# A change to a kernel

A Trainium2 kernel in Tile for eight cores. Each change is traced through the code before it is run; then its result is given, and at the end why.

## The inputs

From the reference program:

~~~python
kernel_name = 'mk_seq_postln_d1_jaxref_r4_40f791'
~~~

The reference program's inputs, by name, type and shape, before any split over the cores:

~~~text
L0_attn_hidden_states: bfloat16 [16, 512, 256]
L0_attn_Wq: bfloat16 [256, 256]
L0_attn_bq: bfloat16 [256]
L0_attn_Wk: bfloat16 [256, 256]
L0_attn_bk: bfloat16 [256]
L0_attn_Wv: bfloat16 [256, 256]
L0_attn_bv: bfloat16 [256]
L0_attn_Wo: bfloat16 [256, 256]
L0_attn_bo: bfloat16 [256]
L0_ffn_w_gate: bfloat16 [704, 256]
L0_ffn_w_up: bfloat16 [704, 256]
L0_ffn_w_down: bfloat16 [256, 704]
~~~

## The kernel

This version passes the check below.

~~~python
import numpy as np
import ml_dtypes
import concourse.bass as bass
from concourse import mybir
from concourse.masks import make_identity
from concourse.libnrt import (
    PhysicalAddress,
    get_dma_mask_from_physical,
    logical_to_physical_core_id,
)
ALU = mybir.AluOpType
AX = mybir.AxisListType
AF = mybir.ActivationFunctionType
ET = mybir.EngineType
F32 = mybir.dt.float32
BF = mybir.dt.bfloat16
F16 = mybir.dt.float16
U16 = mybir.dt.uint16
GROUPS = [list(range(8))]
EPS = 1e-6
LN_EPS = 1e-5
Y2 = 2.0**14
WSH = 544
NT = 8
KD = (128, 128, 96)
def input_shard_spec():
    return {"L0_attn_hidden_states": (("core_a", "core_b", "hbm"), None, None)}
def _to_rank0(arm):
    base = arm.logical - arm.logical % 8
    me = logical_to_physical_core_id(arm.logical, arm.node_id_4)
    to = logical_to_physical_core_id(base, arm.node_id_4)
    return PhysicalAddress.from_phys(to, node_id=arm.node_id_4), get_dma_mask_from_physical(me, to)
def kernel(tc, ins, outs):
    nc = tc.nc
    x_d = ins["L0_attn_hidden_states"]
    out_d = outs[0]
    V, G, A, PE = nc.vector, nc.gpsimd, nc.scalar, nc.tensor
    with (
        tc.sbuf_pool(name="const", bufs=1) as cp,
        tc.sbuf_pool(name="work", bufs=2) as wp,
        tc.psum_pool(name="big", bufs=4) as bigp,
        tc.psum_pool(name="tr", bufs=2) as trp,
        tc.psum_pool(name="acc", bufs=2) as accp,
    ):
        hid = np.arange(128)
        cst_np = ((hid % 8)[:, None] == (hid % 8)[None, :]).astype(np.float32)
        cst_dram = nc.inline_tensor(cst_np.astype(ml_dtypes.bfloat16), name="cst_tab")
        xin = cp.tile([128, 2, 4, 256], BF, name="xin")
        bmask = cp.tile([128, 128], BF, name="bmask")
        idt = cp.tile([128, 128], BF, name="idt")
        wqkv = cp.tile([128, 2, 768], BF, name="wqkv")
        wo = cp.tile([128, 2, 256], BF, name="wo")
        brow = cp.tile([128, 1024], BF, name="brow")
        gu = cp.tile([88, 2, 256], BF, name="gu")
        wd = cp.tile([64, 352], BF, name="wd")
        ones = cp.tile([128, 128], BF, name="ones")
        mhalf = cp.tile([128, 2], F32, name="mhalf")
        ident = idt[:]
        wsh = cp.tile([128, WSH], BF, name="wsh")
        wall = cp.tile([128, 8, WSH], BF, name="wall")
        hqTs = [cp.tile([128, 768], BF, name=f"hqT{k}") for k in range(3)]
        hqTz = cp.tile([128, 256], BF, name="hqTz")
        with tc.manual_schedule(engines={ET.PE, ET.Activation, ET.DVE, ET.Pool, ET.SP}):
            nc.sync.dma_start(out=xin[:, 0, 0], in_=x_d[0].rearrange("(p t) d -> p t d", t=4)[:, 0])
            warm = cp.tile([128, 512], BF, name="warm")
            V.memset(brow[:], 0.0)
            V.memset(warm[:], 0.0)
            def load_b(eng, n):
                i = ("bq", "bk", "bv", "bo").index(n)
                eng.dma_start(out=brow[0:1, 256 * i : 256 * i + 256], in_=ins["L0_attn_" + n][:].unsqueeze(0))
            load_b(G, "bk")
            make_identity(nc, ident)
            load_b(G, "bv")
            load_b(nc.sync, "bq")
            V.memset(ones[:], 0.0)
            V.memset(ones[0:1, :], 1.0)
            epsb = cp.tile([128, 3], F32, name="epsb")
            V.memset(epsb[:, 0:1], EPS * EPS)
            V.memset(epsb[:, 1:2], EPS)
            V.memset(epsb[:, 2:3], LN_EPS)
            def load_w(eng, i, n):
                eng.dma_start(
                    out=wqkv[:, :, 256 * i : 256 * i + 256],
                    in_=ins["L0_attn_" + n][:, :].rearrange("(c p) n -> p c n", p=128),
                )
            load_w(A, 0, "Wq")
            load_w(A, 1, "Wk")
            nc.sync.dma_start(out=xin[:, 0, 1:4], in_=x_d[0].rearrange("(p t) d -> p t d", t=4)[:, 1:4])
            A.preload_act_table_set("natural_log_exp_and_others")
            pid = nc.sync.partition_id()
            for g, n in enumerate(("w_gate", "w_up")):
                s3 = ins["L0_ffn_" + n][:, :].rearrange("(b r j) d -> r b (j d)", j=2, r=8)
                nc.sync.dma_start(out=gu[:, g, :], in_=s3[bass.ds(pid, 1)].squeeze(0).rearrange("b (j d) -> b j d", j=2))
            load_b(G, "bo")
            load_w(A, 2, "Wv")
            A.dma_start(out=bmask[:], in_=cst_dram[:, :])
            s3 = ins["L0_ffn_w_down"][:, :].rearrange("(b r j) i -> r b (j i)", j=2, r=8)
            nc.sync.dma_start(out=wd[:], in_=s3[bass.ds(pid, 1)].squeeze(0).rearrange("b (k i) -> b k i", k=4))
            nc.sync.dma_start(out=xin[:, 1], in_=x_d[1].rearrange("(p t) d -> p t d", t=4))
            for c in range(2):
                nc.sync.dma_start(
                    out=wo[:, c],
                    in_=ins["L0_attn_Wo"][128 * c : 128 * c + 128, :].rearrange("(h e) n -> e h n", e=16),
                )
            def heat(n, hp):
                for _ in range(n):
                    PE.matmul(hp, lhsT=warm[:, 0:128], rhs=warm[:], start=True, stop=True)
            hp0 = accp.tile([128, 512], F32, name="accps")
            heat(5, hp0[:])
            G.memset(mhalf[:], -0.5)
            G.memset(wsh[96:128, 480:544], 0.0)
            G.memset(hqTz[96:128, :], 0.0)
            for t in hqTs:
                G.memset(t[96:128, 512:768], 0.0)
        class QW:
            def __init__(self, w, P, nb, nm):
                self.P, self.nb = P, nb
                self.w3 = w.rearrange("p (b j) -> p b j", j=16)
                self.m = cp.tile([P, nb], F32, name=nm + "m")
                self.s = cp.tile([P, nb], F32, name=nm + "s")
                self.inv = cp.tile([P, nb], F32, name=nm + "i")
                self.y = cp.tile([P, nb * 16], F16, name=nm + "y")
                self.z = cp.tile([P, nb * 16], U16, name=nm + "z")
            def head(self):
                yield V.tensor_reduce(out=self.m[:], in_=self.w3, axis=AX.X, op=ALU.max, apply_absolute_value=True)
                yield V.tensor_scalar(
                    out=self.s[:], in0=self.m[:], scalar1=Y2 / 6.0, scalar2=1e-12 * Y2, op0=ALU.mult, op1=ALU.max
                )
                yield V.reciprocal(out=self.inv[:], in_=self.s[:])
            def scale(self):
                G.tensor_tensor(
                    out=self.y[:].rearrange("p (b j) -> p b j", j=16),
                    in0=self.w3,
                    in1=self.inv[:].unsqueeze(2).broadcast_to([self.P, self.nb, 16]),
                    op=ALU.mult,
                )
            def grid(self):
                yield V.tensor_scalar(out=self.z[:], in0=self.y[:].bitcast(U16), scalar1=255, scalar2=None, op0=ALU.add)
                yield V.tensor_scalar(out=self.z[:], in0=self.z[:], scalar1=0xFE00, scalar2=None, op0=ALU.bitwise_and)
            def back(self, b0, b1, out):
                yield V.tensor_tensor(
                    out=out,
                    in0=self.z[:].bitcast(F16).rearrange("p (b j) -> p b j", j=16)[:, b0:b1],
                    in1=self.s[:, b0:b1].unsqueeze(2).broadcast_to([self.P, b1 - b0, 16]),
                    op=ALU.mult,
                )
        guq = cp.tile([88, 2, 256], BF, name="guq")
        wdq = cp.tile([64, 352], BF, name="wdq")
        qg = QW(gu[:].rearrange("p g d -> p (g d)"), 88, 32, "qg")
        qd = QW(wd[:], 64, 22, "qd")
        def w_back():
            for g in range(2):
                yield from qg.back(16 * g, 16 * g + 16, guq[:, g].rearrange("p (j b) -> p b j", j=16))
        def w_tail():
            yield from qd.grid()
            yield from qd.back(0, 22, wdq[:].rearrange("p (j b) -> p b j", j=16))
        def weights_c():
            tp = trp.tile([128, 1024], BF, name="trps")
            for g in range(2):
                for c in range(2):
                    PE.transpose(
                        out=tp[:, 88 * (2 * g + c) : 88 * (2 * g + c) + 88],
                        in_=guq[:, g, 128 * c : 128 * c + 128],
                        identity=ident[0:88, 0:88],
                    )
            for c in range(3):
                k = KD[c]
                PE.transpose(
                    out=tp[0:k, 352 + 64 * c : 416 + 64 * c],
                    in_=wdq[:, 128 * c : 128 * c + k],
                    identity=ident[0:64, 0:64],
                )
            A.copy(out=wsh[:, 0:480], in_=tp[:, 0:480])
            A.copy(out=wsh[0:96, 480:544], in_=tp[0:96, 480:544])
        def weights_d(cc):
            inc = cc.remote_dma_broadcast_einops(wall[:], wsh[:], remote_sem=cc.sems[-1], repeat="R p f -> S p R f")
            cc.wait_inc(cc.sems[-1], inc, acquire=[wall[:]])
        def ln_stats(mvs, k, src):
            st = wp.tile([128, 6], F32, name="lnst", bufs=4)
            yield V.bn_stats(out=st[:], in_=src)
            yield V.bn_aggr(out=mvs[:, k], in_=st[:])
        def ln_pow(mvs, n):
            rs = wp.tile([128, 3, 2], F32, name="lnrs", bufs=6)
            G.tensor_scalar(out=rs[:, 1, 0:n], in0=mvs[:, 0:n, 1], scalar1=LN_EPS, scalar2=None, op0=ALU.add)
            G.tensor_tensor(out=rs[:, 0, 0:n], in0=rs[:, 1, 0:n], in1=mhalf[:, 0:n], op=ALU.pow)
            return rs
        def ln_exp(mvs, n):
            rs = wp.tile([128, 3, 2], F32, name="lnrs", bufs=6)
            A.activation(out=rs[:, 1, 0:n], in_=mvs[:, 0:n, 1], func=AF.Ln, bias=epsb[:, 2:3])
            A.activation(out=rs[:, 0, 0:n], in_=rs[:, 1, 0:n], func=AF.Exp, scale=-0.5)
            return rs
        def ln_bias(mvs, rs, n):
            yield V.scalar_tensor_tensor(
                out=rs[:, 2, 0:n], in0=mvs[:, 0:n, 0], scalar=-1.0, in1=rs[:, 0, 0:n], op0=ALU.mult, op1=ALU.mult
            )
        x1p = cp.tile([128, NT, 256], BF, name="x1p")
        xq = cp.tile([128, NT, 256], BF, name="xq")
        CH = ((0, 2), (2, 3), (3, 4), (4, 5), (5, 6), (6, 7), (7, 8))
        recvs = [cp.tile([128, 8, 256 * (hi - lo)], BF, name=f"recv{lo}") for lo, hi in CH]
        osb = cp.tile([128, NT, 256], BF, name="osb")
        qT = cp.tile([128, NT, 2, 128], BF, name="qT")
        pex = cp.tile([128, NT, 512], BF, name="pex")
        vts = cp.tile([128, NT, 256], BF, name="vts")
        sm2 = cp.tile([128, 64], F32, name="sm2")
        S = [dict() for _ in range(NT)]
        PR = [dict() for _ in range(4)]
        def perm(ap):
            return ap.rearrange("p (c h e) -> p c e h", h=8, e=16)
        def a_xT(i):
            tpx = trp.tile([128, 1024], BF, name="trps")
            for c in range(2):
                PE.transpose(
                    out=tpx[:, 128 * c : 128 * c + 128],
                    in_=xin[:, i // 4, i % 4, 128 * c : 128 * c + 128],
                    identity=ident,
                )
            S[i]["tpx"] = tpx
        def a_xTc(i):
            xT = wp.tile([128, 256], BF, name="xT", bufs=3)
            A.copy(out=xT[:], in_=S[i]["tpx"][:, 0:256])
            S[i]["xT"] = xT
        def a_qkv(i):
            xT = S[i]["xT"]
            qk = bigp.tile([128, 512], F32, name="bigps")
            vp = bigp.tile([128, 512], F32, name="bigps")
            heat(2 if i >= 3 else 0, qk[:])
            for ps, lo, n in ((qk, 0, 512), (vp, 512, 256)):
                o = ps[:, 0:n]
                for c in range(2):
                    PE.matmul(
                        o,
                        lhsT=xT[:, 128 * c : 128 * c + 128],
                        rhs=perm(wqkv[:, c, lo : lo + n]),
                        start=c == 0,
                        stop=False,
                    )
                PE.matmul(o, lhsT=ones[:], rhs=perm(brow[:, lo : lo + n]), start=False, stop=True)
            S[i]["qk"], S[i]["vp"] = qk, vp
        def a_ve(i):
            ve = wp.tile([128, 256], BF, name="vev", bufs=4)
            A.copy(out=ve[:], in_=S[i]["vp"][:, 0:256])
            S[i]["ve"] = ve
        def a_max(i):
            qk = S[i]["qk"]
            m = wp.tile([128, 32], F32, name="mx", bufs=3)
            yield V.tensor_reduce(
                out=m[:].rearrange("p (g h) -> p g h", h=8),
                in_=qk[:].rearrange("p (g e h) -> p g h e", e=16, h=8),
                axis=AX.X,
                op=ALU.max,
            )
            d = wp.tile([128, 512], BF, name="dsub", bufs=3)
            S[i]["d"] = d
            yield V.tensor_tensor(
                out=d[:].rearrange("p (g e h) -> p g e h", e=16, h=8),
                in0=qk[:].rearrange("p (g e h) -> p g e h", e=16, h=8),
                in1=m[:].rearrange("p (g h) -> p g h", h=8).unsqueeze(2).broadcast_to([128, 4, 16, 8]),
                op=ALU.subtract,
            )
        def a_exp(i):
            A.activation(out=pex[:, i], in_=S[i]["d"][:], func=AF.Exp)
        def a_sumk(i):
            if i < NT - 2:
                sm = wp.tile([128, 32], F32, name="sm", bufs=4)
                S[i]["sm"] = sm[:, 0:16], sm[:, 16:32]
            else:
                o = 16 * (i - NT + 2)
                S[i]["sm"] = sm2[:, o : o + 16], sm2[:, 32 + o : 48 + o]
            yield V.tensor_reduce(
                out=S[i]["sm"][1].rearrange("p (g h) -> p g h", h=8),
                in_=pex[:, i, 256:512].rearrange("p (g e h) -> p g h e", e=16, h=8),
                axis=AX.X,
                op=ALU.add,
            )
        def a_sumq(i):
            cur, w = pex[:, i, 0:256].rearrange("p (g e h) -> p g e h", e=16, h=8), 8
            while w >= 1:
                if w > 1:
                    t = wp.tile([128, 2, w, 8], F32, name=f"sum{w}", bufs=2)
                    o = t[:]
                else:
                    o = S[i]["sm"][0].rearrange("p (g o h) -> p g o h", o=1, h=8)
                yield G.tensor_tensor(out=o, in0=cur[:, :, 0:w], in1=cur[:, :, w : 2 * w], op=ALU.add)
                cur, w = t, w // 2
        def rb(r):
            return r.rearrange("p (c h) -> p c h", h=8).unsqueeze(2).broadcast_to([128, 2, 16, 8])
        def ln_rec(sq, sk, lg, r, n):
            A.activation(out=lg[:, 0:n], in_=sq, func=AF.Ln, bias=epsb[:, 0:1], scale=1.0 + EPS)
            A.activation(out=lg[:, n : 2 * n], in_=sk, func=AF.Ln, bias=epsb[:, 1:2])
            A.activation(out=r[:], in_=lg[:], func=AF.Exp, scale=-1.0)
        def a_ln_exp(i):
            lg = wp.tile([128, 32], F32, name="lg", bufs=3)
            r = wp.tile([128, 32], BF, name="rsm", bufs=3)
            ln_rec(*S[i]["sm"], lg, r, 16)
            S[i]["r"] = r[:, 0:16], r[:, 16:32]
        def a_ln_exp2():
            lg = cp.tile([128, 64], F32, name="lg2")
            r = cp.tile([128, 64], BF, name="rsm2")
            ln_rec(sm2[:, 0:32], sm2[:, 32:64], lg, r, 32)
            S[6]["r"] = r[:, 0:16], r[:, 32:48]
            S[7]["r"] = r[:, 16:32], r[:, 48:64]
        def a_vt(i):
            yield V.tensor_tensor(
                out=vts[:, i].rearrange("p (c e h) -> p c e h", e=16, h=8),
                in0=S[i]["ve"][:].rearrange("p (c e h) -> p c e h", e=16, h=8),
                in1=rb(S[i]["r"][1]),
                op=ALU.mult,
            )
        def a_qn(i):
            qn = wp.tile([128, 256], BF, name="qn", bufs=4)
            S[i]["qn"] = qn
            yield G.tensor_tensor(
                out=qn[:].rearrange("p (c e h) -> p c e h", e=16, h=8),
                in0=pex[:, i, 0:256].rearrange("p (c e h) -> p c e h", e=16, h=8),
                in1=rb(S[i]["r"][0]),
                op=ALU.mult,
            )
        def a_qT(i):
            tpq = trp.tile([128, 1024], BF, name="trps")
            for c in range(2):
                PE.transpose(
                    out=tpq[:, 128 * c : 128 * c + 128], in_=S[i]["qn"][:, 128 * c : 128 * c + 128], identity=ident
                )
            S[i]["tpq"] = tpq
        def a_qTc(i):
            A.copy(out=qT[:, i].rearrange("p c n -> p (c n)"), in_=S[i]["tpq"][:, 0:256])
        TM = {}
        def a_qT2(i):
            tpq = trp.tile([128, 1024], BF, name="trps")
            for k in range(4):
                PE.transpose(
                    out=tpq[:, 128 * k : 128 * k + 128],
                    in_=S[i + k // 2]["qn"][:, 128 * (k % 2) : 128 * (k % 2) + 128],
                    identity=ident,
                )
            S[i]["tpq"] = tpq
        def a_qT2c(i, copy):
            copy(out=qT[:, i : i + 2].rearrange("p t c n -> p (t c n)"), in_=S[i]["tpq"][:, 0:512])
        def b_S(b):
            sps = accp.tile([128, 512], F32, name="accps")
            for c in range(2):
                for t in range(4):
                    i = 4 * b + t
                    PE.matmul(
                        sps[:, 128 * c : 128 * c + 128],
                        lhsT=vts[:, i, 128 * c : 128 * c + 128],
                        rhs=pex[:, i, 256 + 128 * c : 384 + 128 * c],
                        start=t == 0,
                        stop=t == 3,
                    )
            TM[b] = sps
        def b_mask(b):
            sps = TM[b]
            st = wp.tile([128, 2, 128], BF, name="stT")
            TM[b] = st
            yield V.tensor_tensor(
                out=st[:],
                in0=sps[:, 0:256].rearrange("p (c n) -> p c n", c=2),
                in1=bmask[:].unsqueeze(1).broadcast_to([128, 2, 128]),
                op=ALU.mult,
            )
        def b_T(b):
            st = TM[b]
            tps = accp.tile([128, 512], F32, name="accps")
            for c in range(2):
                PE.matmul(tps[:, 256 * c : 256 * c + 256], lhsT=st[:, c], rhs=wo[:, c], start=True, stop=True)
            TM[b] = tps
        def b_Tc(b, copy):
            T = wp.tile([128, 2, 256], BF, name="Tm")
            copy(out=T[:].rearrange("p c n -> p (c n)"), in_=TM[b][:])
            TM[b] = T
        def a_x1(pr):
            xp = accp.tile([128, 512], F32, name="accps")
            PR[pr]["xp"] = xp
            for k in range(2):
                i = 2 * pr + k
                T = TM[i // 4]
                o = xp[:, 256 * k : 256 * k + 256]
                PE.matmul(o, lhsT=ident, rhs=xin[:, i // 4, i % 4], start=True, stop=False)
                PE.matmul(o, lhsT=ones[:], rhs=brow[:, 768:1024], start=False, stop=False)
                for c in range(2):
                    PE.matmul(o, lhsT=qT[:, i, c], rhs=T[:, c], start=False, stop=c == 1)
        def a_bn(pr):
            mvs = wp.tile([128, 2, 2], F32, name="lnmv", bufs=4)
            PR[pr]["mv"] = mvs
            g = [ln_stats(mvs, k, PR[pr]["xp"][:, 256 * k : 256 * k + 256]) for k in range(2)]
            for _ in range(2):
                for k in range(2):
                    next(g[k])
                    yield
        def a_rs(pr):
            PR[pr]["rs"] = (ln_exp if pr < 2 else ln_pow)(PR[pr]["mv"], 2)
        def a_nb(pr):
            yield from ln_bias(PR[pr]["mv"], PR[pr]["rs"], 2)
        def a_ln(pr):
            rs = PR[pr]["rs"]
            for k in range(2):
                A.activation(
                    out=x1p[:, 2 * pr + k].rearrange("p (j b) -> p b j", j=16),
                    in_=PR[pr]["xp"][:, 256 * k : 256 * k + 256].rearrange("p (b j) -> p b j", j=16),
                    func=AF.Identity,
                    bias=rs[:, 2, k : k + 1],
                    scale=rs[:, 0, k : k + 1],
                )
        def a_quant(pr):
            xs4 = x1p[:, 2 * pr : 2 * pr + 2].rearrange("p t (j b) -> p t j b", j=16)
            m = wp.tile([128, 32], F32, name="xm")
            yield V.tensor_reduce(
                out=m[:].rearrange("p (t b) -> p t b", t=2),
                in_=x1p[:, 2 * pr : 2 * pr + 2].rearrange("p t (j b) -> p t b j", j=16),
                axis=AX.X,
                op=ALU.max,
                apply_absolute_value=True,
            )
            s = wp.tile([128, 32], BF, name="xs")
            inv = wp.tile([128, 32], BF, name="xi")
            yield V.tensor_scalar(out=s[:], in0=m[:], scalar1=Y2 / 6.0, scalar2=1e-12 * Y2, op0=ALU.mult, op1=ALU.max)
            with nc.allow_low_precision("bf16 scale"):
                rcp = V.reciprocal(out=inv[:], in_=s[:])
            yield rcp
            y = wp.tile([128, 2, 256], F16, name="xy")
            z = wp.tile([128, 2, 256], U16, name="xz")
            def bc(a):
                return a[:].rearrange("p (t b) -> p t b", t=2).unsqueeze(2).broadcast_to([128, 2, 16, 16])
            yield V.tensor_tensor(out=y[:].rearrange("p t (j b) -> p t j b", j=16), in0=xs4, in1=bc(inv), op=ALU.mult)
            yield V.tensor_scalar(out=z[:], in0=y[:].bitcast(U16), scalar1=255, scalar2=None, op0=ALU.add)
            yield V.tensor_scalar(out=z[:], in0=z[:], scalar1=0xFE00, scalar2=None, op0=ALU.bitwise_and)
            yield V.tensor_tensor(
                out=xq[:, 2 * pr : 2 * pr + 2].rearrange("p t (j b) -> p t j b", j=16),
                in0=z[:].bitcast(F16).rearrange("p t (j b) -> p t j b", j=16),
                in1=bc(s),
                op=ALU.mult,
            )
        def f_xT(pr):
            tpx = trp.tile([128, 1024], BF, name="trps")
            if pr == 2:
                heat(6, tpx[:].bitcast(F32))
            for k in range(4):
                PE.transpose(
                    out=tpx[:, 128 * k : 128 * k + 128],
                    in_=xq[:, 2 * pr + k // 2, 128 * (k % 2) : 128 * (k % 2) + 128],
                    identity=ident,
                )
            PR[pr]["tpx"] = tpx
        def f_xTc(pr, copy):
            xqT = wp.tile([128, 512], BF, name="xqT", bufs=2)
            copy(out=xqT[:], in_=PR[pr]["tpx"][:, 0:512])
            for k in range(2):
                S[2 * pr + k]["xqT"] = xqT[:, 256 * k : 256 * k + 256]
        def f_gu(i):
            xqT = S[i]["xqT"]
            ps = {}
            for g in range(2):
                for q in range(2):
                    t = bigp.tile([128, 512], F32, name="bigps")
                    ps[g, q] = t
                    for c in range(2):
                        lo = 176 * g + 88 * c + 44 * q
                        PE.matmul(
                            t[:, 0:352],
                            lhsT=xqT[:, 128 * c : 128 * c + 128],
                            rhs=wall[:, :, lo : lo + 44].rearrange("p r (b j) -> p r j b", j=2),
                            start=c == 0,
                            stop=c == 1,
                        )
            S[i]["gu"] = ps
        def f_silu(i):
            ps = S[i]["gu"]
            sg = wp.tile([128, 2, 352], BF, name="sg", bufs=3)
            for q in range(2):
                A.activation(out=sg[:, q], in_=ps[0, q][:, 0:352], func=AF.Silu)
            S[i]["sg"] = sg
        def f_ue(i):
            ps = S[i]["gu"]
            ue = wp.tile([128, 2, 352], BF, name="ue", bufs=3)
            for q in range(2):
                A.copy(out=ue[:, q], in_=ps[1, q][:, 0:352])
            S[i]["ue"] = ue
        def bch(a):
            return a[:].rearrange("p (q b) -> p q b", q=2).unsqueeze(2).broadcast_to([128, 2, 16, 22])
        def v4(a):
            return a.rearrange("p (q j b) -> p q j b", q=2, j=16)
        def f_h1(i):
            h = wp.tile([128, 704], BF, name="hh", bufs=3)
            S[i]["h"] = h
            yield V.tensor_tensor(
                out=h[:],
                in0=S[i]["sg"][:].rearrange("p q n -> p (q n)"),
                in1=S[i]["ue"][:].rearrange("p q n -> p (q n)"),
                op=ALU.mult,
            )
            hm = wp.tile([128, 44], F32, name="hm", bufs=3)
            yield V.tensor_reduce(
                out=hm[:].rearrange("p (q b) -> p q b", q=2),
                in_=h[:].rearrange("p (q j b) -> p q b j", q=2, j=16),
                axis=AX.X,
                op=ALU.max,
                apply_absolute_value=True,
            )
            hs = wp.tile([128, 44], BF, name="hs", bufs=4)
            S[i]["hs"] = hs
            yield V.tensor_scalar(out=hs[:], in0=hm[:], scalar1=Y2 / 6.0, scalar2=1e-12 * Y2, op0=ALU.mult, op1=ALU.max)
        def f_h2(i):
            hs = S[i]["hs"]
            hi = wp.tile([128, 44], BF, name="hi", bufs=3)
            with nc.allow_low_precision("bf16 scale"):
                rcp = V.reciprocal(out=hi[:], in_=hs[:])
            yield rcp
            hy = wp.tile([128, 704], F16, name="hy", bufs=3)
            hz = wp.tile([128, 704], U16, name="hz", bufs=3)
            S[i]["hz"] = hz
            yield (G if i < 3 else V).tensor_tensor(out=v4(hy[:]), in0=v4(S[i]["h"][:]), in1=bch(hi), op=ALU.mult)
            if i < 3:
                yield
                yield
            yield V.tensor_scalar(out=hz[:], in0=hy[:].bitcast(U16), scalar1=255, scalar2=None, op0=ALU.add)
            yield V.tensor_scalar(out=hz[:], in0=hz[:], scalar1=0xFE00, scalar2=None, op0=ALU.bitwise_and)
        def f_hq(i, eng):
            hq = wp.tile([128, 704], BF, name="hq", bufs=3)
            S[i]["hq"] = hq
            yield eng.tensor_tensor(out=v4(hq[:]), in0=v4(S[i]["hz"][:].bitcast(F16)), in1=bch(S[i]["hs"]), op=ALU.mult)
        def f_last(i):
            hs = S[i]["hs"]
            hi = wp.tile([128, 44], BF, name="hi", bufs=3)
            with nc.allow_low_precision("bf16 scale"):
                rcp = V.reciprocal(out=hi[:], in_=hs[:])
            yield rcp
            hy = wp.tile([128, 704], F16, name="hy", bufs=3)
            hz = wp.tile([128, 704], U16, name="hz", bufs=3)
            hq = wp.tile([128, 704], BF, name="hq", bufs=3)
            S[i]["hq"] = hq
            def half(a, q):
                return a[:, 352 * q : 352 * q + 352]
            def j3(a, q):
                return half(a, q).rearrange("p (j b) -> p j b", j=16)
            def sc(a, q):
                return a[:, 22 * q : 22 * q + 22].unsqueeze(1).broadcast_to([128, 16, 22])
            for q in range(2):
                yield V.tensor_tensor(out=j3(hy, q), in0=j3(S[i]["h"], q), in1=sc(hi, q), op=ALU.mult)
            for q in range(2):
                yield V.tensor_scalar(
                    out=half(hz, q), in0=half(hy, q).bitcast(U16), scalar1=255, scalar2=None, op0=ALU.add
                )
            for q in range(2):
                yield V.tensor_scalar(
                    out=half(hz, q), in0=half(hz, q), scalar1=0xFE00, scalar2=None, op0=ALU.bitwise_and
                )
            for q in range(2):
                yield V.tensor_tensor(out=j3(hq, q), in0=j3(hz, q).bitcast(F16), in1=sc(hs, q), op=ALU.mult)
        def f_hT(i):
            tph = trp.tile([128, 1024], BF, name="trps")
            if i == 0:
                heat(4, tph[:].bitcast(F32))
            hq = S[i]["hq"]
            for q, c in ((0, 0), (0, 1), (0, 2), (1, 0), (1, 1), (1, 2)):
                k = KD[c]
                o = 256 * q + 128 * c if c < 2 else 512 + 128 * q
                PE.transpose(
                    out=tph[0:k, o : o + 128],
                    in_=hq[:, 352 * q + 128 * c : 352 * q + 128 * c + k],
                    identity=ident,
                )
            S[i]["tph"] = tph
        def f_hTc(i):
            tph = S[i]["tph"]
            hqT = hqTs[i % 3]
            A.copy(out=hqT[:, 0:512], in_=tph[:, 0:512])
            A.copy(out=hqT[0:96, 512:768], in_=tph[0:96, 512:768])
            S[i]["hqT"] = [hqT[:, 128 * k : 128 * k + 128] for k in range(6)]
        def f_hTlast(i):
            tpz = bigp.tile([128, 512], F32, name="bigps")[:].bitcast(BF)
            hq = S[i]["hq"]
            hqT = hqTs[i % 3]
            for q in range(2):
                tph = trp.tile([128, 1024], BF, name="trps")
                for c in range(3):
                    k = KD[c]
                    PE.transpose(
                        out=tph[:, 128 * c : 128 * c + 128] if c < 2 else tpz[0:k, 128 * q : 128 * q + 128],
                        in_=hq[:, 352 * q + 128 * c : 352 * q + 128 * c + k],
                        identity=ident,
                    )
                A.copy(out=hqT[:, 256 * q : 256 * q + 256], in_=tph[:, 0:256])
            S[i]["tpz"] = tpz
            S[i]["hqT"] = [hqT[:, 128 * k : 128 * k + 128] for k in range(4)]
            S[i]["hqT"] += [hqTz[:, 128 * k : 128 * k + 128] for k in range(2)]
        def f_hTz(i):
            V.tensor_copy(out=hqTz[0:96, :], in_=S[i]["tpz"][0:96, 0:256])
        def f_dn(i):
            run(f_dng(i))
        def f_dng(i):
            hqT = S[i]["hqT"]
            if i < NT - 2:
                yp = accp.tile([128, 512], F32, name="accps")
            else:
                yp = bigp.tile([128, 512], F32, name="bigps")
            PE.matmul(yp[:, 0:256], lhsT=ident, rhs=x1p[:, i], start=True, stop=False)
            for n, (q, c) in enumerate(((0, 0), (0, 1), (1, 0), (1, 1), (0, 2), (1, 2))):
                lo = 352 + 64 * c
                PE.matmul(
                    yp[:, 0:256],
                    lhsT=hqT[n],
                    rhs=wall[:, :, lo : lo + 64].rearrange("p r (b j q) -> p q r j b", j=2, q=2)[:, q],
                    start=False,
                    stop=n == 5,
                )
                if n == 3:
                    yield
            S[i]["yp"] = yp
        def f_bn(i):
            mv = wp.tile([128, 1, 2], F32, name="lnmv2", bufs=4)
            S[i]["mv"] = mv
            yield from ln_stats(mv, 0, S[i]["yp"][:, 0:256])
        def f_rs(i):
            S[i]["rs"] = (ln_exp if i >= 4 else ln_pow)(S[i]["mv"], 1)
        def f_nb(i):
            yield from ln_bias(S[i]["mv"], S[i]["rs"], 1)
        def f_lnv(i, eng):
            with nc.allow_low_precision("bf16 output"):
                eng.tensor_scalar(
                    out=osb[:, i].rearrange("p (b j) -> p j b", j=16),
                    in0=S[i]["yp"][:, 0:256].rearrange("p (j b) -> p j b", j=16),
                    scalar1=S[i]["mv"][:, 0, 0:1],
                    scalar2=S[i]["rs"][:, 0, 0:1],
                    op0=ALU.subtract,
                    op1=ALU.mult,
                )
        def f_ln(i):
            rs = S[i]["rs"]
            A.activation(
                out=osb[:, i].rearrange("p (b j) -> p j b", j=16),
                in_=S[i]["yp"][:, 0:256].rearrange("p (j b) -> p j b", j=16),
                func=AF.Identity,
                bias=rs[:, 2, 0:1],
                scale=rs[:, 0, 0:1],
            )
        def send(cc, ch):
            lo, hi = CH[ch]
            recv = recvs[ch]
            b, t, n = lo // 4, lo % 4, hi - lo
            for arm in tc.SwitchCoreId([ET.Pool, ET.SP], n=128):
                rank = arm.logical % 8
                if rank:
                    to, mask = _to_rank0(arm)
                    cc.remote_dma(
                        recv[:, rank],
                        osb[:, lo:hi].rearrange("p t d -> p (t d)"),
                        remote_sem=cc.sems[ch],
                        pid=to.pnc,
                        routing_id=to.rid,
                        dma_engine_mask=mask,
                    )
                else:
                    if ch == 0:
                        cc.wait_entry_barrier(synchronizes=[])
                    dst = out_d.rearrange("(r b) (p t) d -> b p r t d", b=2, t=4)[b, :, :, t : t + n, :]
                    nc.sync.dma_start(out=dst[:, 0], in_=osb[:, lo:hi])
                    inc = 0
                    for r in range(1, 8):
                        me = logical_to_physical_core_id(arm.logical + r, arm.node_id_4)
                        tp_ = logical_to_physical_core_id(arm.logical, arm.node_id_4)
                        inc += get_dma_mask_from_physical(me, tp_).bit_count()
                    cc.wait_inc(cc.sems[ch], inc, acquire=[recv[:]])
                    nc.sync.dma_start(
                        out=dst[:, 1:8].rearrange("p r t d -> p r (t d)"),
                        in_=recv[:, 1:8],
                    )
        def ok(i):
            return 0 <= i < NT
        def at(fn, i):
            if ok(i):
                fn(i)
        def gen(fn, i, *a):
            return fn(i, *a) if ok(i) else iter(())
        def run(*gens):
            gens = list(gens)
            while gens:
                for g in list(gens):
                    try:
                        next(g)
                    except StopIteration:
                        gens.remove(g)
        def chain(*gens):
            for g in gens:
                yield from g
        sends = tc.collective(replica_groups=GROUPS, shared_outs=[wall[:]] + [r[:] for r in recvs], sems=len(CH) + 1)
        nothing = iter(())
        def phase1(s, cc):
            if s == -1:
                a_qkv(0)
            at(a_xT, s + 2)
            at(a_exp, s - 1)
            at(a_ln_exp, s - 2)
            at(a_xTc, s + 2)
            if s >= 0:
                at(a_qkv, s + 1)
            at(a_ve, s + 1)
            if s == 6:
                b_S(0)
            extra = {
                0: lambda: qg.head(),
                1: lambda: qd.head(),
                2: lambda: chain(qg.grid(), w_back()),
                3: lambda: w_tail(),
            }.get(s, lambda: nothing)()
            main = a_max(s) if ok(s) else nothing
            for g in (main, gen(a_sumk, s - 1), extra, main):
                next(g, None)
            run(extra)
            sq = gen(a_sumq, s - 1)
            next(sq, None)
            run(gen(a_vt, s - 2))
            run(gen(a_qn, s - 2))
            run(sq)
            if s == 6:
                run(b_mask(0))
            at(a_qT, s - 3)
            at(a_qTc, s - 3)
            if s == 0:
                qg.scale()
            if s == 1:
                qd.scale()
            if s == 4:
                weights_c()
            if s == 5:
                weights_d(cc)
            if s == 6:
                b_T(0)
                b_Tc(0, A.copy)
        def turn():
            a_exp(6)
            a_ln_exp(5)
            a_x1(0)
            a_x1(1)
            run(a_max(7))
            a_exp(7)
            run(a_sumk(6))
            sq = a_sumq(6)
            next(sq)
            run(a_bn(0))
            a_rs(0)
            run(a_vt(5))
            run(a_qn(5))
            run(sq)
            a_qT2(4)
            run(a_sumk(7))
            run(a_sumq(7))
            run(a_nb(0))
            a_ln(0)
            run(a_bn(1))
            a_rs(1)
            a_ln_exp2()
            hp = bigp.tile([128, 512], F32, name="bigps")
            heat(6, hp[:])
            q0, q1 = a_quant(0), a_quant(1)
            next(q0)
            run(a_nb(1))
            A.preload_act_table_set("silu_and_others")
            a_ln(1)
            next(q0)
            next(q0)
            run(a_vt(6))
            run(a_qn(6))
            next(q0)
            run(a_vt(7))
            run(a_qn(7))
            b_S(1)
            run(q0)
            f_xT(0)
            heat(2, hp[:])
            f_xTc(0, A.copy)
            run(b_mask(1))
            b_T(1)
            a_qT2c(4, A.copy)
            run(q1)
            f_gu(0)
            a_qT2(6)
            f_silu(0)
            f_ue(0)
            f_gu(1)
            f_silu(1)
            f_ue(1)
            h0 = f_h1(0)
            next(h0)
            b_Tc(1, V.tensor_copy)
            run(h0)
            f_xT(1)
            f_xTc(1, A.copy)
            a_qT2c(6, A.copy)
            a_x1(2)
            a_x1(3)
            f_gu(2)
        H1 = [f_h1(i) for i in range(NT)]
        def seq(*gens):
            for g in gens:
                next(g)
        def phase2(u, cc):
            at(f_silu, u + 1)
            at(f_ue, u + 1)
            if u == 1:
                f_gu(3)
            if u == 4:
                f_xT(3)
                f_xTc(3, A.copy)
            h, h2, bn = H1[u], gen(f_h2, u - 1), gen(f_bn, u - 3)
            if u == 1:
                bn = chain(a_bn(2), a_bn(3))
                run(h, bn, h2)
            elif u == 2:
                nx, q, nb = H1[3], a_quant(2), a_nb(3)
                seq(h, h2, h2, h, q, h, q, q, nb, q, nx, q, h2, h2, h2, q, h2, q)
            elif u == 3:
                nx, q = H1[4], a_quant(3)
                seq(h2, h2, h, q, h, bn, q, bn, q, q, h2, h2, h2, q, h2, q, nx, q)
            elif u < NT - 1:
                seq(h2, h, h2, bn, h, bn, h2, H1[u + 1], h2)
            else:
                seq(h2, h2, bn, h2, bn, h2, h, h)
            if u == 1:
                a_rs(2)
                run(f_hq(0, G))
                a_rs(3)
                run(a_nb(2))
                a_ln(2)
            if u == 2:
                run(f_hq(1, G))
            if u > 3:
                run(f_hq(u - 2, G))
            if u >= 5:
                send(cc, u - 5)
            if u == NT - 1:
                hp = bigp.tile([128, 512], F32, name="bigps")
                heat(3, hp[:])
            at(f_hT, u - 2)
            if u == NT - 1:
                f_rs(4)
            at(f_hTc, u - 2)
            if u >= 3:
                at(f_gu, u + 2)
            if u == 2:
                a_ln(3)
            at(f_dn, u - 2)
            if u < NT - 1:
                at(f_rs, u - 3)
                run(gen(f_nb, u - 3))
                at(f_ln, u - 3)
            if u == 2:
                f_xT(2)
                f_xTc(2, A.copy)
                f_gu(4)
            if u == NT - 2:
                A.preload_act_table_set("natural_log_exp_and_others")
        def drain(cc):
            run(f_hq(6, G))
            run(f_nb(4))
            f_ln(4)
            run(H1[7])
            f_hT(6)
            f_hTc(6)
            last, b5, b6 = f_last(7), f_bn(5), f_bn(6)
            seq(last, last, last, b5, last, b5)
            f_rs(5)
            run(last)
            send(cc, 3)
            f_lnv(5, V)
            send(cc, 4)
            f_dn(6)
            f_hTlast(7)
            next(b6)
            f_hTz(7)
            next(b6)
            f_rs(6)
            f_dn(7)
            run(f_nb(6))
            f_ln(6)
            run(f_bn(7))
            f_rs(7)
            send(cc, 5)
            f_lnv(7, V)
            send(cc, 6)
        with sends as cc:
            with tc.manual_schedule(engines={ET.PE, ET.Activation, ET.DVE, ET.Pool}):
                for s in range(-2, 7):
                    phase1(s, cc)
                turn()
                for u in range(1, NT):
                    phase2(u, cc)
                drain(cc)
~~~

## The check

Each version is built for the chip and then run in the instruction-level simulator with its race detector on. The run must end, and the outputs must be finite and agree with the reference within bounds. A version can fail by a data race, a semaphore race, a deadlock, NaN or inf, wrong values, a read of memory that it has not written, or a refusal by the build. The simulator fills memory that was never written with NaN and refuses most reads of bytes that still belong to an earlier tile. Tile gives a tile its slot at its first write; tiles of one tag take their slots in the order in which the code first writes them, while other ready work may be reordered; a deadlock over slots is found when the kernel is built.

## Change 1, to the kernel above

~~~diff
--- before.py
+++ after.py
@@ -76,6 +76,8 @@
             V.memset(ones[0:1, :], 1.0)
             epsb = cp.tile([128, 3], F32, name="epsb")
             V.memset(epsb[:, 0:1], EPS * EPS)
+            one44 = cp.tile([128, 44], BF, name="one44")
+            V.memset(one44[:], 1.0)
             V.memset(epsb[:, 1:2], EPS)
             V.memset(epsb[:, 2:3], LN_EPS)
             def load_w(eng, i, n):
@@ -504,7 +506,14 @@
             hs = S[i]["hs"]
             hi = wp.tile([128, 44], BF, name="hi", bufs=3)
             with nc.allow_low_precision("bf16 scale"):
-                rcp = V.reciprocal(out=hi[:], in_=hs[:])
+                if i == 3:
+                    rcp = G.tensor_tensor(out=hi[:], in0=one44[:], in1=hs[:], op=ALU.divide)
+                elif i == 4:
+                    rcp = G.tensor_scalar(out=hi[:], in0=hs[:], scalar1=-1.0, scalar2=None, op0=ALU.pow)
+                elif i == 5:
+                    rcp = G.reciprocal(out=hi[:], in_=hs[:])
+                else:
+                    rcp = V.reciprocal(out=hi[:], in_=hs[:])
             yield rcp
             hy = wp.tile([128, 704], F16, name="hy", bufs=3)
             hz = wp.tile([128, 704], U16, name="hz", bufs=3)
~~~

### Trace

1. The hunks, in order.
 - Hunk 1 adds `one44 = cp.tile([128, 44], BF, name="one44")` in the bufs=1 pool `const`, and `V.memset(one44[:], 1.0)` between two `epsb` memsets on DVE, inside the first `manual_schedule`.
 - Hunk 2, in `f_h2`, chooses how `hi` (tag `hi`, bufs=3, [128,44] bf16) is made: i=3 `G.tensor_tensor(... op=ALU.divide)`, i=4 `G.tensor_scalar(... scalar1=-1.0, op0=ALU.pow)`, i=5 `G.reciprocal`, otherwise `V.reciprocal`. No PSUM bank and no explicit semaphore is touched.

2. `one44`: who writes it? `V.memset(one44[:], 1.0)` covers all 128x44 elements in the setup block; the only reader is the i=3 branch in `f_h2`, far later. The name is local to `kernel`, bound before `f_h2` is called. Growth is 88 bytes of data per partition, one small padded slot; the sum of the pool is not needed. Closed.

3. Which trips reach the new branches? `phase2(u)` uses `gen(f_h2, u - 1)` for u=1..7, so i=0..6; `f_last(7)` keeps its own `V.reciprocal`. So i=3 runs at u=4, i=4 at u=5, i=5 at u=6. All three are reached.

4. Do the generator step counts still match? Each branch has one instruction and then `yield rcp`. For i>=3 the yields are reciprocal, multiply, add, and: four. At u=4, `seq(h2, h, h2, bn, h, bn, h2, H1[u + 1], h2)` takes four `next(h2)` calls, and `bn` two. `h` takes two here, its first having been taken as `nx` at u=3. At u=7, i=6 takes four as before. No StopIteration arises.

5. Ordering: `hs` is written by DVE in `f_h1`. For i=3, `H1[3]` has its first step at u=2 as `nx`, and at u=3 `h` is H1[3], taken twice: `seq(h2, h2, h, q, h, ...)`, which gives the reduce and the scale. So `S[3]["hs"]` is set before `f_h2(3)` starts at u=4; its body runs lazily at the first `next`. For u=5, H1[4]: first at u=3 as `nx`, then two at u=4. For u=6, H1[5]: one at u=4, two at u=5. Now Pool reads what DVE wrote and DVE reads what Pool wrote; Tile generates these cross-engine semaphores, and `hi` slots rotate by 3 with releases tracked.

6. Could the Pool queue close a cycle? At u=4 the Pool stream has `f_hq(1, G)` from u=2, then the new divide, then `f_hq(2, G)`. The divide waits only for `hs` of tile 3 and for the slot of `hi` of tile 0, whose reader was the Pool multiply at i=0, earlier on Pool. At u=5, the pow precedes `send(cc, 0)`, which comes after `run(f_hq(3, G))`. At u=6 the reciprocal needs H1[5], done on DVE at u=5, and `hi` slot of tile 2, read earlier on Pool by its multiply (`i < 3`). At i=6 the slot of tile 3 was read by DVE. Every wait points backwards in code order, so no cycle.

7. Are the operands legal? All are SBUF: `hs`, `one44`, `hi` are bf16 work tiles, so the GpSimd ban on PSUM is not met. Pool `pow` is already used in `ln_pow` as a `tensor_tensor` op with fp32 operands; here it is a `tensor_scalar` with an immediate. `divide` on Pool with bf16 appears nowhere else, and neither does a Pool `reciprocal`. The Trainium skill does not say which ALU ops the Pool engine takes. It names the Vector engine's reciprocal as a hardware iterative divide, and says Pool runs software kernels, which suggests no hard limit on `divide`. The open question is whether `G.reciprocal` exists and is accepted for Pool: the lines that decide are in the builder and are not printed.

8. Low precision: all branches sit under `with nc.allow_low_precision("bf16 scale")`, so a bf16 output is permitted.

9. Values: `hs` is at least 1e-12*2^14 = 1.6e-8, positive, so `hs`^-1 is at most about 6e7 and finite in bf16. 1/hs, hs**-1.0 and reciprocal round to the same bf16 value or one ulp apart. `hi` only places `hy` on the fp4-like grid, and `hs` scales back, so a one-ulp change flips a few roundings at borders. The maximum becomes about 6*2^-14 in F16 with an already rounded bf16 scale; the grid is unaffected otherwise. No NaN, no large error.

10. Setup neighbours: the memset on DVE lies between two independent memsets of `epsb`; nothing there waits on it.

11. Weighing: ordering, slots, counts and values close. The riskiest access is the Pool reading `hs` and writing `hi`, closed by Tile's tracked dependencies. What stays open is engine legality: three different forms of one reciprocal, spread over three tiles, two of them unused by the rest of the code on Pool. The `pow` form has support in `ln_pow`; `divide` and `reciprocal` on Pool have none. No printed line refuses them, yet refusal by the build is the one live fault. The forecast is a pass by a modest margin, with a build refusal as the alternative.

Verdict before the run: it passes the check (chance of passing: 60 in 100).

### Result

The version was refused by the build.

~~~text
AssertionError: tensor_tensor on nc.gpsimd: divide with in0 dt.bfloat16, in1 dt.bfloat16 and out dt.bfloat16 has no Pool-engine datapath: with a floating-point out the Pool engine runs only pow, or add, subtract and mult on floating-point inputs (neuron-cc: NCC_IBIR766 "the Pool engine only supports pow/add/subtract/mult for float TensorTensor", or NCC_IXCG966 / NCC_IXCG083 when in0 is a 32- or 64-bit integer); use nc.vector.tensor_tensor
~~~

## Trying a fix

The build refuses a `tensor_tensor` on `nc.gpsimd` whose op is divide and whose `in0`, `in1` and `out` are all bfloat16: with a floating-point out, Pool runs only pow, add, subtract and mult. Only the `i == 3` line of `f_h2` matches: `one44`, `hs` and `hi` are BF tiles and the op is `ALU.divide`. It is traced in `phase2(4)`, where `gen(f_h2, u - 1)` has i = 3, before the branches for 4 and 5 are reached. A repair has to supply 1/`hs` on Pool by a listed op. `hs` raised to -1.0 does so as a `tensor_tensor`, so the constant tile becomes the exponent and the operands swap. Going to `V` would undo the move to Pool. The message judges neither the `tensor_scalar` pow nor `G.reciprocal`; no other printed `G.tensor_tensor` divides.

~~~diff
--- before.py
+++ after.py
@@ -78,5 +78,5 @@
             V.memset(epsb[:, 0:1], EPS * EPS)
             one44 = cp.tile([128, 44], BF, name="one44")
-            V.memset(one44[:], 1.0)
+            V.memset(one44[:], -1.0)
             V.memset(epsb[:, 1:2], EPS)
             V.memset(epsb[:, 2:3], LN_EPS)
@@ -508,5 +508,5 @@
             with nc.allow_low_precision("bf16 scale"):
                 if i == 3:
-                    rcp = G.tensor_tensor(out=hi[:], in0=one44[:], in1=hs[:], op=ALU.divide)
+                    rcp = G.tensor_tensor(out=hi[:], in0=hs[:], in1=one44[:], op=ALU.pow)
                 elif i == 4:
                     rcp = G.tensor_scalar(out=hi[:], in0=hs[:], scalar1=-1.0, scalar2=None, op0=ALU.pow)
~~~

The `i == 3` line now uses pow, which the message lists, in the form `ln_pow` already uses; -1.0 is exact in bf16 and `hs` is positive, so `hi` is finite. Instruction counts, slots and space are unchanged. The refusal came before the branches for 4 and 5 were built, so a second one may be hidden there, most likely at `G.reciprocal`. That risk holds the forecast near even. Chance of passing: 52 in 100.

The patched version was refused by the build.

~~~text
AssertionError: tensor_scalar on nc.gpsimd: op0=pow and op1=bypass must each be one of bypass, add, subtract, mult, max, min, is_equal, is_gt, is_ge, is_le, is_lt, the Pool engine's TENSOR_SCALAR op set (neuron-cc: NCC_IXCG966 "Instruction engine check failed (Pool)"; a bit-vector op pair is a Vector-engine-only form there, NCC_IBIR766). not_equal and the bit-vector ops run on nc.vector.tensor_scalar; divide, pow, mod and abs_max on neither engine's tensor_scalar
~~~

### A second try, on top of the first

The first fault is gone: the divide is no longer refused, and a second one that it hid now shows. The message refuses a Pool `tensor_scalar` with op0=pow and op1=bypass, since pow is not in that instruction's op set on Pool, nor on Vector. That is the `i == 4` line of `f_h2`, with `scalar1=-1.0` and `scalar2=None`, traced in `phase2(5)`; the change brought it in. A repair has to supply the power through `tensor_tensor`, where the earlier message lists pow and where the `i == 3` line has now been built. The exponent tile `one44` serves it unchanged. The `i == 5` line, `G.reciprocal`, comes one trip later and no run has reached it. Reciprocal is in neither printed Pool op list, so it is likely the same slip, and takes the same form; all three tiles stay on Pool.

~~~diff
--- before.py
+++ after.py
@@ -507,10 +507,6 @@
             hi = wp.tile([128, 44], BF, name="hi", bufs=3)
             with nc.allow_low_precision("bf16 scale"):
-                if i == 3:
+                if 3 <= i < 6:
                     rcp = G.tensor_tensor(out=hi[:], in0=hs[:], in1=one44[:], op=ALU.pow)
-                elif i == 4:
-                    rcp = G.tensor_scalar(out=hi[:], in0=hs[:], scalar1=-1.0, scalar2=None, op0=ALU.pow)
-                elif i == 5:
-                    rcp = G.reciprocal(out=hi[:], in_=hs[:])
                 else:
                     rcp = V.reciprocal(out=hi[:], in_=hs[:])
~~~

Tiles 3, 4 and 5 now share one Pool instruction that the build took for tile 3, and each still makes one yield, so the `seq` counts hold. `hs` is complete before each trip's `f_h2`, and the waits between DVE and Pool are Tile's. `one44` is written once in setup. What remains is a small rounding difference of pow in bf16 and an order of the queues not yet simulated; both weigh little. Chance of passing: 91 in 100.

The patched version passed the check.

The run confirms that the build takes the `tensor_tensor` `pow` for tiles 3 to 5 and that the outputs stay within bounds; it was not run on a chip. The patch cures the fault for the check and keeps the work on Pool, but gives up the change's three different forms. `G.reciprocal` was replaced on a guess: both printed op lists belong to other instructions, and no run built that line.

## Why change 1 failed

The rule that decides comes from the builder's messages: Pool accepts operations per instruction, and the dtypes count too. `pow` belongs to its floating-point `tensor_tensor`, yet not to its `tensor_scalar`, and `divide` belongs to neither. `nc.allow_low_precision("bf16 scale")` concerns precision and adds no operation.

Before the change, `f_h2` took each reciprocal on Vector with `V.reciprocal`, so neither Pool rule was touched.

On a chip. The build refuses this version, so no program exists and nothing reaches a chip.

The trace in hindsight. Step 7 came to the right line and let it through. It noted that `divide` on Pool "appears nowhere else", then took the Pool engine's software kernels as a sign of "no hard limit on `divide`". Loadable software says nothing about which operations the built-in instruction accepts. It also noted that `ln_pow` uses `pow` as a `tensor_tensor` while the new line is a `tensor_scalar`, and step 11 still counted that as support; the second refusal turned on this difference. Step 7 put the open question on `G.reciprocal`, which no run built. It also called `one44` a work tile, though it comes from the pool `const`; it is in SBUF all the same. Step 11 kept a refusal as the alternative but ranked a pass above it.

The printed passing code held the warning: its Pool `tensor_tensor` calls use only `ALU.mult`, `ALU.add` and `ALU.pow`, its one Pool `tensor_scalar` uses `ALU.add`, and all three reciprocal sites that write bf16 (`a_quant`, `f_h2` and `f_last`) use `V.reciprocal`. That pattern does not prove a ban, but it gave the new forms no support.

Step 6 left out Pool work before the divide: the i=2 multiply of `f_h2`, and `f_rs(0)` through `ln_pow`, both at u=3. It also says that the divide waits only for `hs` and the slot of `hi`, though the divide reads `one44` too, which the setup block wrote long before. The patched version, with its Pool instructions in the same places, ran to its end. Step 9's claim of at most one ulp between the three forms rests on nothing printed; the last run shows only that `pow` in the `tensor_tensor` form keeps the outputs within bounds.

To carry over. When a change moves an instruction to the Pool engine, check the operation against what Pool accepts for that very instruction and those dtypes, separately from memory space and precision. Here a `tensor_tensor` with a floating-point out allows only pow, or add, subtract and mult on floating-point inputs, and `tensor_scalar` does not take pow at all.
